# A change to a kernel

A Trainium2 kernel in raw Bass. Each change is traced through the code before it is run; then its result is given, and at the end why.

## The inputs

From the reference program:

~~~python
kernel_name = 'mk_metaformer_d4_conv_nchw384_r4_38385e'
~~~

The reference program's inputs, by name, type and shape:

~~~text
x: float32 [16, 96, 16, 16]
L0_conv_w_large: float32 [96, 1, 13, 13]
L0_conv_w_small: float32 [96, 1, 3, 3]
L0_conv_g_l: float32 [96]
L0_conv_b_l: float32 [96]
L0_conv_m_l: float32 [96]
L0_conv_v_l: float32 [96]
L0_conv_g_s: float32 [96]
L0_conv_b_s: float32 [96]
L0_conv_m_s: float32 [96]
L0_conv_v_s: float32 [96]
L0_conv_g_i: float32 [96]
L0_conv_b_i: float32 [96]
L0_conv_m_i: float32 [96]
L0_conv_v_i: float32 [96]
L0_ffn_gate_w: float32 [96, 4]
L0_ffn_gate_b: float32 [4]
L0_ffn_w1: float32 [4, 96, 384]
L0_ffn_b1: float32 [4, 384]
L0_ffn_w2: float32 [4, 384, 96]
L0_ffn_b2: float32 [4, 96]
L1_conv_Wq: float32 [96, 24]
L1_conv_q_scale: float32 [96]
L1_conv_q_bias: float32 [96]
L1_conv_Wk: float32 [96, 96]
L1_conv_k_scale: float32 [96]
L1_conv_k_bias: float32 [96]
L1_conv_Wv: float32 [192, 96]
L1_conv_v_scale: float32 [192]
L1_conv_v_bias: float32 [192]
L1_conv_Wp: float32 [24, 192]
L1_conv_p_scale: float32 [24]
L1_conv_p_bias: float32 [24]
L1_conv_Wo: float32 [96, 24]
L1_conv_o_scale: float32 [96]
L1_conv_o_bias: float32 [96]
L1_ffn_gate_w: float32 [96, 4]
L1_ffn_gate_b: float32 [4]
L1_ffn_w1: float32 [4, 96, 384]
L1_ffn_b1: float32 [4, 384]
L1_ffn_w2: float32 [4, 384, 96]
L1_ffn_b2: float32 [4, 96]
L2_conv_w_v: float32 [96, 1, 3, 3]
L2_conv_b_v: float32 [96]
L2_conv_w_q: float32 [96, 1, 3, 3]
L2_conv_b_q: float32 [96]
L2_conv_w_k: float32 [96, 1, 3, 3]
L2_conv_b_k: float32 [96]
L2_conv_w_off1: float32 [96, 1, 3, 3]
L2_conv_b_off1: float32 [96]
L2_conv_ln_g: float32 [96]
L2_conv_ln_b: float32 [96]
L2_conv_w_off2: float32 [2, 96]
L2_conv_w_out: float32 [96, 96]
L2_ffn_gate_w: float32 [96, 4]
L2_ffn_gate_b: float32 [4]
L2_ffn_w1: float32 [4, 96, 384]
L2_ffn_b1: float32 [4, 384]
L2_ffn_w2: float32 [4, 384, 96]
L2_ffn_b2: float32 [4, 96]
L3_conv_wq_dw: float32 [96, 1, 3, 3]
L3_conv_wq_bn_g: float32 [96]
L3_conv_wq_bn_b: float32 [96]
L3_conv_wq_bn_m: float32 [96]
L3_conv_wq_bn_v: float32 [96]
L3_conv_wq_pw: float32 [128, 96]
L3_conv_wkv_dw: float32 [96, 1, 3, 3]
L3_conv_wkv_bn_g: float32 [96]
L3_conv_wkv_bn_b: float32 [96]
L3_conv_wkv_bn_m: float32 [96]
L3_conv_wkv_bn_v: float32 [96]
L3_conv_wkv_pw: float32 [256, 96]
L3_conv_wo: float32 [96, 128]
L3_conv_bo: float32 [96]
L3_ffn_W1: float32 [384, 96]
L3_ffn_b1: float32 [384]
L3_ffn_W2: float32 [96, 384]
L3_ffn_b2: float32 [96]
~~~

## The kernel

This version passes the check below. Parts that the changes do not touch are left out, as marked.

~~~python
from contextlib import ExitStack
import numpy as np
import concourse.bass as bass
from concourse import mybir
F32 = mybir.dt.float32
F32R = mybir.dt.float32r
ALU = mybir.AluOpType
ACT = mybir.ActivationFunctionType
AX = mybir.AxisListType
P = 128
C = 96
CB = C + 1
NI = 16
SIDE = 16
PIX = SIDE * SIDE
NT = NI * PIX // P
# ... lines 17 to 19 left out
NG = C // GC
NE, HID = 4, 4 * C
KC = HID // P
GT = 4
GW = GT * P
HEADS, KD, DH = 6, 16, 32
# ... lines 26 to 30 left out
def wait(eng, sem, count):
    if isinstance(count, int) and count <= 0:
        return
    eng.wait_ge(sem, count)
class Chain:
    def __init__(self, eng, sem, start=0):
        self.eng, self.sem, self.start, self.n = eng, sem, start, 0
    def sync(self, ins):
        ins.then_inc(self.sem, 1)
        self.n += 1
        self.eng.wait_ge(self.sem, self.start + self.n)
def layernorm_stats(dve, chain, tiles, stats, mean, var, eps, rows=P):
    n = len(tiles)
    for j, tile in enumerate(tiles):
        last = dve.bn_stats(stats[0:rows, j, :], tile)
    chain.sync(last)
    s = stats[0:rows, 0:n, :]
    dve.tensor_tensor(mean[0:rows, 0:n], s[:, :, 1], s[:, :, 4], ALU.subtract)
    chain.sync(dve.tensor_tensor(var[0:rows, 0:n], s[:, :, 2], s[:, :, 5], ALU.add))
    dve.scalar_tensor_tensor(out=mean[0:rows, 0:n], in0=mean[0:rows, 0:n], scalar=0.25,
                             in1=mean[0:rows, 0:n], op0=ALU.mult, op1=ALU.mult)
    chain.sync(dve.tensor_scalar(var[0:rows, 0:n], var[0:rows, 0:n], 1.0 / C, eps, ALU.mult, ALU.add))
    chain.sync(dve.tensor_tensor(var[0:rows, 0:n], var[0:rows, 0:n], mean[0:rows, 0:n], ALU.add))
def layernorm_apply(dve, chain, tiles, outs, stats, mean, rstd, rows=P):
    n = len(tiles)
    s = stats[0:rows, 0:n, :]
    chain.sync(dve.tensor_tensor(mean[0:rows, 0:n], s[:, :, 1], s[:, :, 4], ALU.add))
    chain.sync(dve.tensor_scalar(mean[0:rows, 0:n], mean[0:rows, 0:n], 0.5, None, ALU.mult))
    for j, (tile, out) in enumerate(zip(tiles, outs)):
        last = dve.tensor_scalar(out, tile, mean[0:rows, j:j + 1], rstd[0:rows, j:j + 1],
                                 ALU.subtract, ALU.mult)
    return last
# ... lines 63 to 65 left out
    def sb(self, name, shape, dtype=F32):
        return self.ctx.enter_context(self.nc.sbuf_tensor(f"{self.tag}_{name}", shape, dtype))
# ... lines 68 to 76 left out
        sp.dma_start(t[tuple(slice(None) for _ in t.shape)], A[f"{name}_{n}"]).then_inc(T["moe_in"][n], 16)
# ... lines 78 to 85 left out
class WeightWork:
    def __init__(self, s, T, bank):
        self.T, self.bank = T, bank
        self.w1, self.w2 = T["l3_w1"], T["l3_w2"]
# ... lines 90 to 119 left out
    def dve_centre(self, dve, chain):
        w1, w2, mu = self.w1, self.w2, self.mu
# ... lines 122 to 127 left out
        for k in range(KC):
            part = self.w2_groups(k)
# ... lines 130 to 137 left out
    def dve_binarise(self, dve, chain):
        w1, w2f, sg = self.w1, self.w2f, self.sg
# ... lines 140 to 144 left out
def l0_conv(nc, T, A):
    with ExitStack() as ctx:
        s = Scope(nc, ctx, "l0c")
        x0 = T["X"]
        xn = s.sb("xn", [P, 2, C, SIDE])
        xt = s.sb("xt", [P, NG, NI, SIDE])
# ... lines 151 to 159 left out
        mhalf = s.sb("mhalf", [P, 3 * NG])
        stats = s.sb("stats", [P, NT, 6])
        mean = s.sb("mean", [P, NT])
        var = s.sb("var", [P, NT])
        rstd = s.sb("rstd", [P, NT])
        conv = s.sb("conv", [P, 2, PIX])
        back = x0[:, :, :].rearrange("p (h x) c -> p h x c", h=2)
        tp = [s.psum(f"tp{i}", [P, 512]) for i in range(2)]
# ... lines 168 to 173 left out
        dve_step, band_done, full_done, xn_done = (s.sem(n) for n in
            ("dve_step", "band_done", "full_done", "xn_done"))
        turned, xt_done, conv_done, conv_out, back_done, back_out = (s.sem(n) for n in
# ... lines 177 to 231 left out
        def _(dve):
# ... lines 233 to 236 left out
            tiles = [x0[:, t, :] for t in range(NT)]
# ... lines 238 to 280 left out
        def _(pe):
            ident = T["ident"]
# ... lines 283 to 292 left out
            def conv_group(g):
# ... lines 294 to 299 left out
                for n, r in enumerate(order):
                    d = r - KL // 2
                    lo, hi = max(0, -d), min(SIDE, SIDE - d)
# ... lines 303 to 320 left out
def moe(nc, T, A, layer):
    w1, w2, gw, b2 = T["moe"][layer]
    X, ident = T["X"], T["ident"]
    STEPS = NT // GT
    UPS = 4
    with ExitStack() as ctx:
# ... lines 327 to 329 left out
        xn = s.sb("xn", [P, GT, C])
        xt = s.sb("xt", [CB, 2, GW])
        xh = s.sb("xh", [CB, 2, GW], F32R)
        xl = s.sb("xl", [CB, 2, GW], F32R)
        hid = s.sb("hid", [P, NE * KC, GW])
        stats = s.sb("stats", [P, GT, 6])
        mean = s.sb("mean", [P, GT])
        var = s.sb("var", [P, GT])
        rstd = s.sb("rstd", [P, GT])
        mhalf = s.sb("mhalf", [P, GT])
# ... lines 340 to 346 left out
        up = [s.psum(f"up{i}", [P, 512]) for i in range(UPS)]
        tp = s.psum("tp", [P, 512])
        gp = s.psum("gp", [P, 512])
        dn = [s.psum(f"dn{i}", [P, 512]) for i in range(2)]
# ... lines 351 to 377 left out
        def _(pool):
# ... lines 379 to 383 left out
            def rstd_of(g):
                pool.wait_ge(var_done, g + 1)
                pool.tensor_tensor(rstd[:, :], var[:, :], mhalf[:, :], ALU.pow).then_inc(rstd_done, 1)
            def exp_of(g):
                pool.wait_ge(logit_done, g + 1)
                pool.tensor_tensor(prob[:, :, :], euler[:, :].rearrange("p (t e) -> p t e", e=NE),
                                   logit[:, :, :], ALU.pow).then_inc(exp_done, 1)
# ... lines 391 to 394 left out
        def _(dve):
            STATS, APPLY, GATES = 4, 2, 15
            EACH = STATS + APPLY + GATES + 2 * NE
            def stats_of(g, chain):
                layernorm_stats(dve, chain, [X[:, GT * g + j, :] for j in range(GT)], stats, mean, var, 1e-5)
                dve.sem_inc(var_done, 1)
            def apply_of(g, chain):
                wait(dve, rstd_done, g + 1)
                wait(dve, turned, g)
                layernorm_apply(dve, chain, [X[:, GT * g + j, :] for j in range(GT)],
                                [xn[:, j, :] for j in range(GT)], stats, mean, rstd).then_inc(xn_done, 1)
            def low_of(g, p):
                wait(dve, xt_done, g + 1)
                dve.tensor_tensor(xl[0:C, p, :], xt[0:C, p, :], xh[0:C, p, :].bitcast(F32), ALU.subtract
                                  ).then_inc(xl_done, 1)
            def gates_of(g, p, chain):
# ... lines 411 to 415 left out
                dve.sem_inc(logit_done, 1)
                dve.sem_inc(gates_read, 1)
# ... lines 418 to 448 left out
            def expert_sum(g, p, e, chain):
# ... lines 450 to 455 left out
                dve.sem_inc(added, 1)
# ... lines 457 to 484 left out
        def _(act):
            def gelus(g, e):
                for k in range(KC):
                    n = e * KC + k
                    if k == 0:
                        wait(act, down_done, NE * (g - 1) + e + 1)
                    wait(act, up_done, NE * KC * g + n + 1)
                    act.activation(hid[:, n, :], up[n % UPS][:, :], ACT.Gelu).then_inc(hid_done, 1)
            def turned_out(g, p):
                wait(act, turned, g + 1)
                act.activation(xh[0:C, p, :], tp[0:C, :], ACT.Copy)
                act.activation(xt[0:C, p, :], tp[0:C, :], ACT.Copy).then_inc(xt_done, 1)
            act.wait_ge(T["moe_in"][layer], 64)
            act.wait_ge(consts, 2)
            act.activation(xh[C:CB, :, :], xt[C:CB, :, :], ACT.Copy)
            act.activation(xl[C:CB, :, :], xt[C:CB, :, :], ACT.Copy, scale=0.0)
            act.activation(expert(w1h, 0), expert(w1, 0), ACT.Copy).then_inc(w_high, 1)
            turned_out(0, 0)
            for e in range(1, NE):
                act.activation(expert(w1h, e), expert(w1, e), ACT.Copy).then_inc(w_high, 1)
# ... lines 505 to 515 left out
        def _(pe):
            def turn(g):
                wait(pe, xn_done, g + 1)
                wait(pe, xt_done, g)
                for j in range(GT):
                    last = pe.transpose(tp[0:C, j * P:(j + 1) * P], xn[:, j, :], ident[:, :])
                last.then_inc(turned, 1)
            def gates(g, p):
                wait(pe, xt_done, g + 1)
# ... lines 525 to 529 left out
            def ups(g, p, e):
                if e == 0:
                    wait(pe, xl_done, g + 1)
                for k in range(KC):
                    n = e * KC + k
                    wait(pe, hid_done, NE * KC * g + n - UPS + 1)
                    bank = up[n % UPS][:, :]
                    pe.matmul(bank, w1h[:, n, :], xh[:, p, :], start=True, stop=False)
                    pe.matmul(bank, w1l[:, n, :], xh[:, p, :], start=False, stop=False)
                    pe.matmul(bank, w1h[:, n, :], xl[:, p, :], start=False, stop=True).then_inc(up_done, 1)
            def downs(g, e):
                wait(pe, hid_done, NE * KC * g + (e + 1) * KC)
                wait(pe, added, NE * g + e - 1)
                for j in range(GT):
                    for k in range(KC):
                        n = e * KC + k
                        last = pe.matmul(dn[e % 2][:, j * C:(j + 1) * C], hid[:, n, j * P:(j + 1) * P], w2[:, n, :],
                                         start=(k == 0), stop=(k == KC - 1))
                last.then_inc(down_done, 1)
# ... lines 549 to 567 left out
def l1_attention(nc, T, A):
    X, ident = T["X"], T["ident"]
# ... lines 570 to 574 left out
    with ExitStack() as ctx:
# ... lines 576 to 580 left out
        w2 = s.sb("w2", [C, 2, C])
        pbx = s.sb("pbx", [DS, CT + 1])
        xn = s.sb("xn", [P, 2, 2, P])
# ... lines 584 to 596 left out
        stats = s.sb("stats", [P, NT, 6])
        diff = s.sb("diff", [P, NT])
        mean = s.sb("mean", [P, NT])
        var = s.sb("var", [P, NT])
        rstd = s.sb("rstd", [P, NT])
        mhalf = s.sb("mhalf", [P, NT])
# ... lines 603 to 611 left out
        S = {n: s.sem(n) for n in names}
# ... lines 613 to 616 left out
        def operand(kind, b, h):
            g, lo = h // 2, KS3 * (h % 2)
# ... lines 619 to 621 left out
        def _(pool):
            pool.memset(mhalf[:, :], -0.5).then_inc(S["consts"], 1)
            pool.memset(vs[:, :, :, :], 1.0).then_inc(S["vs_ones"], 1)
            pool.wait_ge(S["consts"], 1)
            def rstd_of(n, part):
                pool.wait_ge(S["var_done"], n + 1)
                pool.tensor_tensor(rstd[:, part], var[:, part], mhalf[:, part], ALU.pow).then_inc(S["rstd_done"], 1)
            rstd_of(0, slice(0, FIRST))
            def twice(b):
                wait(pool, S["xn_in"], b + 1)
                wait(pool, S["x_low"], b - 1)
                pool.tensor_copy(xn[:, b % 2, :, C:CT], xn[:, b % 2, :, C - DS:C]).then_inc(S["xn_done"], 1)
# ... lines 634 to 652 left out
        def _(dve):
            chain = Chain(dve, S["dve_step"])
            def ln_stats(lo, hi):
# ... lines 656 to 658 left out
                part = slice(lo, hi)
# ... lines 660 to 667 left out
                dve.sem_inc(S["var_done"], 1)
            def ln_apply(b):
                wait(dve, S["rstd_done"], 1 + (2 * b >= FIRST) + (2 * b >= SECOND))
# ... lines 671 to 768 left out
        def _(act):
            def tokens_out(b):
                wait(act, S["tok_in"], b + 1)
                wait(act, S["unit_in"], 3 * (b - RX2 + 1))
                wait(act, S["y_in"], b - RX + 1)
                act.activation(xs[:, b % RX2, :], m3[:, 0:PIX], ACT.Copy)
                act.activation(xi[:, b % RX, :], m3[:, 0:PIX], ACT.Copy).then_inc(S["x_high"], 1)
            def unit_high(b, n):
                wait(act, S["unit_in"], 3 * b + n + 1)
                wait(act, S["unit_done"], 3 * (b - 1) + n + 1)
                act.activation(high[:, n, :], unit_bank[n][:, :], ACT.Copy).then_inc(S["unit_high"], 1)
            def maxima_high(b):
                wait(act, S["nm_in"], b + 1)
                wait(act, S["nm_done"], b)
                act.activation(nmh[:, :], m3[:, 0:PIX], ACT.Copy).then_inc(S["nm_high"], 1)
# ... lines 784 to 804 left out
            act.activation(wh[:, :, :, :].rearrange("p a g n -> p (a g n)"),
                           wqk[:, :, :, :].rearrange("p a g n -> p (a g n)"), ACT.Copy).then_inc(S["w_high"], 1)
# ... lines 807 to 827 left out
        def _(pe):
# ... lines 829 to 834 left out
            def turn_tokens(b):
                wait(pe, S["xn_done"], b + 1)
# ... lines 837 to 977 left out
def l2_sample(nc, T, A, R):
    X, ident = T["X"], T["ident"]
    Q, K, V = R["Q"], R["K"], R["V"]
    TAPS = KS * KS
    with ExitStack() as ctx:
# ... lines 983 to 985 left out
        xn = s.sb("xn", [P, 2, C])
# ... lines 987 to 989 left out
        on = s.sb("on", [P, C])
# ... lines 991 to 997 left out
        stats = s.sb("stats", [P, 2, 6])
        mean = s.sb("mean", [P, 2])
        var = s.sb("var", [P, 2])
        rstd = s.sb("rstd", [P, 2])
# ... lines 1002 to 1005 left out
        mhalf = s.sb("mhalf", [P, 2])
        tp, qp, kp, op, fp, gp, vp, sp_ = (s.psum(n, [P, 512]) for n in
# ... lines 1008 to 1012 left out
        S = {n: s.sem(n) for n in names}
        block = ctx.enter_context(nc.Block())
        @block.gpsimd
        def _(pool):
# ... lines 1017 to 1019 left out
            pool.memset(mhalf[:, :], -0.5).then_inc(S["consts"], 1)
            pool.wait_ge(S["consts"], 1)
            pool.memset(diag[C:P, :, :, :], 0.0).then_inc(S["consts"], 1)
            pool.wait_ge(S["consts"], 2)
            def tokens_rstd(b):
                wait(pool, S["var_done"], b + 1)
                pool.tensor_tensor(rstd[:, :], var[:, :], mhalf[:, :], ALU.pow).then_inc(S["rstd_done"], 1)
# ... lines 1027 to 1046 left out
        def _(dve):
            def ln_stats(b, chain):
                layernorm_stats(dve, chain, [X[:, 2 * b + t, :] for t in range(2)], stats, mean, var, 1e-6)
                dve.sem_inc(S["var_done"], 1)
            def ln_apply(b, chain):
                wait(dve, S["rstd_done"], b + 1)
                wait(dve, S["turned"], b)
                layernorm_apply(dve, chain, [X[:, 2 * b + t, :] for t in range(2)], [xn[:, t, :] for t in range(2)],
                                stats, mean, rstd).then_inc(S["xn_done"], 1)
# ... lines 1056 to 1066 left out
            def body(b, p, last):
# ... lines 1068 to 1070 left out
                for t in range(1, TAPS):
# ... lines 1072 to 1076 left out
                    if t == TAPS_A:
# ... lines 1078 to 1082 left out
                        dve.sem_inc(S["ovar_done"], 1)
# ... lines 1084 to 1095 left out
            dve.wait_ge(S["consts"], 1)
# ... lines 1097 to 1107 left out
        def _(act):
            def tokens_out(b, p):
                wait(act, S["turned"], b + 1)
                wait(act, S["k_in"], b - 1)
                wait(act, S["val_done"], b - 1)
                act.activation(xp[0:C, p, 1:SIDE + 1, 1:SIDE + 1],
                               tp[0:C, 0:PIX].rearrange("c (y x) -> c y x", x=SIDE), ACT.Copy
                               ).then_inc(S["xp_done"], 1)
            def first_tap(b, p):
                wait(act, S["xp_done"], b + 1)
                wait(act, S["vt_in"], b - 1)
                act.activation(val[:, p, :].rearrange("c (y x) -> c y x", x=SIDE), xp[0:C, p, 0:SIDE, 0:SIDE],
                               ACT.Identity, scale=taps[:, 3, 0:1], bias=bias[:, 3:4]).then_inc(S["tap_done"], 1)
            def sampled_out(b):
                wait(act, S["smp_in"], b + 1)
                act.activation(V[:, b, :], sp_[0:C, 0:KPIX], ACT.Copy).then_inc(S["smp_out"], 1)
# ... lines 1124 to 1152 left out
            act.wait_ge(S["consts"], 1)
# ... lines 1154 to 1158 left out
        def _(pe):
            def turn(b):
                wait(pe, S["xn_done"], b + 1)
                wait(pe, S["xp_done"], b)
                for t in range(2):
                    ins = pe.transpose(tp[0:C, t * P:(t + 1) * P], xn[:, t, :], ident[:, :])
                ins.then_inc(S["turned"], 1)
# ... lines 1166 to 1186 left out
            def body(b, p, last):
# ... lines 1188 to 1195 left out
                pe.transpose(fp[:, 0:C], off[:, :], ident[0:C, 0:C]).then_inc(S["on_in"], 1)
# ... lines 1197 to 1201 left out
                pe.transpose(fp[0:C, 0:P], on[:, :], ident[:, :]).then_inc(S["og_in"], 1)
# ... lines 1203 to 1211 left out
            pe.wait_ge(S["consts"], 2)
# ... lines 1213 to 1215 left out
def l2_mix(nc, T, A, R):
    X, ident = T["X"], T["ident"]
    Q, K, V = R["Q"], R["K"], R["V"]
    with ExitStack() as ctx:
# ... lines 1220 to 1229 left out
        at = s.sb("at", [HG * KP, 2, N3 * QP])
# ... lines 1231 to 1236 left out
        S = {n: s.sem(n) for n in names}
# ... lines 1238 to 1292 left out
        def _(act):
# ... lines 1294 to 1296 left out
            def scores_out(b, p):
                wait(act, S["at_in"], b + 1)
                wait(act, S["o_in"], b - 1)
                act.activation(at[:, p, :], ap_[p][0:HG * KP, 0:N3 * QP], ACT.Copy).then_inc(S["at_out"], 1)
# ... lines 1301 to 1373 left out
QG = 5
GI = NI // QG
TG = GI * PIX // P
QB, Q_EPS = 128.0, 1e-5
def l3_conv(nc, T, A):
    X, ident = T["X"], T["ident"]
    TAPS = KS * KS
    VW = INNER + INNER + C
    with ExitStack() as ctx:
# ... lines 1383 to 1389 left out
        xn = s.sb("xn", [P, 2, C])
# ... lines 1391 to 1403 left out
        stats = s.sb("stats", [P, 2, 6])
        mean = s.sb("mean", [P, 2])
        var = s.sb("var", [P, 2])
        rstd = s.sb("rstd", [P, 2])
        mhalf = s.sb("mhalf", [P, 2])
        tp, qp, cp, kv0, kv1, pp, zp, yp = (s.psum(n, [P, 512]) for n in
# ... lines 1410 to 1415 left out
        S = {n: s.sem(n) for n in names}
# ... lines 1417 to 1426 left out
        def _(pool):
            pool.memset(xp[:, :, :, :], 0.0)
            pool.memset(ones[:, :], 1.0)
            pool.memset(mhalf[:, :], -0.5).then_inc(S["consts"], 1)
            pool.wait_ge(S["consts"], 1)
            pool.memset(diag[C:P, :, :], 0.0).then_inc(S["consts"], 1)
            pool.wait_ge(S["consts"], 2)
            pool.wait_ge(S["v_eps"], 1)
            pool.tensor_tensor(inv[:, :], shift[:, :], mhalf[0:C, :], ALU.pow).then_inc(S["bn_pow"], 1)
            with pool.Fori(0, NI) as b:
                pool.wait_ge(S["var_done"], b + 1)
                pool.tensor_tensor(rstd[:, :], var[:, :], mhalf[:, :], ALU.pow).then_inc(S["rstd_done"], 1)
                pool.wait_ge(S["xn_done"], b + 1)
# ... lines 1440 to 1445 left out
        def _(dve):
            def ln_stats(b, chain):
                layernorm_stats(dve, chain, [X[:, 2 * b + t, :] for t in range(2)], stats, mean, var, 1e-6)
                dve.sem_inc(S["var_done"], 1)
            def ln_apply(b, chain):
                wait(dve, S["rstd_done"], b + 1)
                wait(dve, S["turned"], b)
                layernorm_apply(dve, chain, [X[:, 2 * b + t, :] for t in range(2)], [xn[:, t, :] for t in range(2)],
                                stats, mean, rstd).then_inc(S["xn_done"], 1)
# ... lines 1455 to 1469 left out
            def body(b, p, last):
# ... lines 1471 to 1478 left out
                dve.sem_inc(S["qt_out"], 1)
# ... lines 1480 to 1496 left out
                dve.tensor_tensor(z[:, :, :].rearrange("p t c -> p (t c)"), pp[:, INNER:3 * INNER],
                                  prod[:, :, :].rearrange("p t c -> p (t c)"), ALU.subtract).then_inc(S["z_out"], 1)
# ... lines 1499 to 1501 left out
            dve.sem_inc(S["v_eps"], 1)
# ... lines 1503 to 1510 left out
            for t in range(TAPS):
                ins = dve.tensor_scalar(diag[0:C, t, :], ident[0:C, 0:C], taps[:, 0, t:t + 1], None, ALU.mult)
# ... lines 1513 to 1519 left out
            dve.tensor_reduce(dtot[:, :], dsum[:, :, :, :].rearrange("p b t h -> p (b t h)"), AX.X, ALU.add
                              ).then_inc(S["tot_done"], 1)
            dve.wait_ge(S["y_out"], NI)
            last = Chain(dve, S["dve_step"], base + (NI - 1) * EACH + LAST)
# ... lines 1524 to 1529 left out
        def _(act):
            def tokens_out(b, p):
                wait(act, S["turned"], b + 1)
                wait(act, S["yq_in"], b - 1)
                wait(act, S["ykv_done"], b - 1)
                act.activation(xp[0:C, p, 1:SIDE + 1, 1:SIDE + 1],
                               tp[0:C, 0:PIX].rearrange("c (y x) -> c y x", x=SIDE), ACT.Copy
                               ).then_inc(S["xp_done"], 1)
            def first_tap(b, p):
                wait(act, S["xp_done"], b + 1)
                wait(act, S["kv_in"], b)
                act.activation(ykv[:, :].rearrange("c (y x) -> c y x", x=SIDE), xp[0:C, p, 0:SIDE, 0:SIDE],
                               ACT.Identity, scale=taps[:, 1, 0:1], bias=shift[:, 1:2]).then_inc(S["tap_done"], 1)
            def queries_out(b):
# ... lines 1544 to 1546 left out
                act.activation(q[:, :], tp[:, 0:PIX], ACT.Copy).then_inc(S["q_out"], 1)
            def kv_out(b):
                wait(act, S["kv_in"], b + 1)
                wait(act, S["z_out"], b)
                for t, bank in enumerate((kv0, kv1)):
                    act.activation(kv[:, t, :], bank[:, 0:2 * INNER], ACT.Copy)
                for t, bank in enumerate((kv0, kv1)):
                    ins = act.activation(vw[:, 2 * b + t, :], bank[:, 2 * INNER:VW], ACT.Copy)
                ins.then_inc(S["kv_out"], 1)
            def z_turned(b):
                wait(act, S["zt_in"], b + 1)
                act.activation(zt[:, :, :].rearrange("p t n -> p (t n)"), zp[:, 0:2 * P], ACT.Copy, scale=L3_SCALE
                               ).then_inc(S["zt_out"], 1)
            def body(b, p, last):
                kv_out(b)
                if not last:
                    tokens_out(b + 1, 1 - p)
# ... lines 1564 to 1569 left out
            tokens_out(0, 0)
# ... lines 1571 to 1575 left out
        def _(pe):
            def turn(b):
                wait(pe, S["xn_done"], b + 1)
                wait(pe, S["q_out"], b)
                for t in range(2):
                    ins = pe.transpose(tp[0:C, t * P:(t + 1) * P], xn[:, t, :], ident[:, :])
                ins.then_inc(S["turned"], 1)
# ... lines 1583 to 1591 left out
            def queries(b):
                wait(pe, S["yq_out"], b + 1)
                pe.matmul(tp[:, 0:PIX], wq[:, :], yq[:, :], start=True, stop=True).then_inc(S["q_in"], 1)
# ... lines 1595 to 1599 left out
            def keys_values(b):
                wait(pe, S["ykv_done"], b + 1)
                wait(pe, S["kv_out"], b)
                for t, bank in enumerate((kv0, kv1)):
# ... lines 1604 to 1619 left out
            def turn_z(b):
                wait(pe, S["z_out"], b + 1)
                wait(pe, S["zt_out"], b)
                for t in range(2):
                    ins = pe.transpose(zp[:, t * P:(t + 1) * P], z[:, t, :], ident[:, :])
# ... lines 1625 to 1628 left out
                for t in range(2):
                    ins = pe.matmul(yp[:, t * C:(t + 1) * C], zt[:, t, :], wo[:, :], start=True, stop=True)
                ins.then_inc(S["y_in"], 1)
            def body(b, p, last):
                first = isinstance(b, int) and b == 0
                keys_values(b)
                if not last:
                    turn(b + 1)
                if not first:
                    turn_z(b - 1)
                keys_by_values(b)
                if not last:
                    conv_q(b + 1, 1 - p)
                if not first:
                    project(b - 1)
                queries_by_ktv(b)
                if not last:
                    queries(b + 1)
            pe.matmul(pp[0:C, 0:C], wvt[:, :], wo[:, :], start=True, stop=True).then_inc(S["vw_in"], 1)
            turn(0)
            pe.wait_ge(S["diag_done"], 1)
            pe.wait_ge(S["consts"], 2)
            pe.wait_ge(S["vw_out"], 1)
            conv_q(0, 0)
            queries(0)
            images(pe, body)
            turn_z(NI - 1)
            project(NI - 1)
            pe.wait_ge(S["tot_done"], 1)
            pe.matmul(pp[:, 0:1], ones[:, :], dtot[:, :], start=True, stop=True).then_inc(S["m0_in"], 1)
def l3_ffn(nc, T, A, out):
    X, ident = T["X"], T["ident"]
# ... lines 1661 to 1856 stand in the diff
        T = {"X": s.sb("X", [P, NT, C]), "ident": s.sb("ident", [P, P])}
        T["scratch"] = nc.dram_tensor("conv_scratch", [NT * P, C], F32).ap()
        T["moe"] = [(s.sb(f"w1_{n}", [CB, NE * KC, P]), s.sb(f"w2_{n}", [P, NE * KC, C]),
                     s.sb(f"gw_{n}", [CB, NE]), s.sb(f"b2_{n}", [P, NE, C])) for n in range(3)]
        for name in LATE:
            shape = list(A[name].shape)
            T[name] = s.sb(name, [C, 2 * INNER + C] if name == "l3_wkv" else shape)
        T["late_in"] = s.sem("late_in")
        T["stored"] = [s.sem(f"stored{h}") for h in range(2)]
        T["reread"] = [s.sem(f"reread{h}") for h in range(2)]
        T["moe_in"] = [s.sem(f"moe_in{n}") for n in range(3)]
        before = nc.snapshot_sems()
        l0_conv(nc, T, A)
        moe(nc, T, A, 0)
        l1_attention(nc, T, A)
        moe(nc, T, A, 1)
        nc.clear_and_free_semaphores(nc.allocated_since(before))
        nc.all_engine_barrier()
        l2_conv(nc, T, A)
        moe(nc, T, A, 2)
        l3_conv(nc, T, A)
        l3_ffn(nc, T, A, out)
def layouts(v):
    f = np.float32
    v = {k: np.asarray(a) for k, a in v.items()}
    x = v["x"]
    A = {"ident": np.eye(P, dtype=f)}
    A["x_rows"] = np.ascontiguousarray(
        np.transpose(x.reshape(2, 8, C, SIDE, SIDE), (1, 3, 0, 4, 2)).reshape(P, NT, C))
    def band(w):
        k = w.shape[-1]
        out = np.zeros((GC, SIDE, NG, k, SIDE), f)
# ... lines 1889 to 1902 left out
    for n in range(3):
        g = lambda name: v[f"L{n}_ffn_{name}"]
        w1 = np.concatenate([np.transpose(g("w1"), (1, 0, 2)).reshape(C, NE * HID), g("b1").reshape(1, -1)])
        A[f"w1_{n}"] = w1.reshape(CB, NE * KC, P)
        A[f"w2_{n}"] = np.ascontiguousarray(
            np.transpose(g("w2").reshape(NE * KC, P, C), (1, 0, 2)))
        A[f"gw_{n}"] = np.concatenate([g("gate_w"), g("gate_b").reshape(1, -1)])
        A[f"b2_{n}"] = np.ascontiguousarray(np.broadcast_to(g("b2")[None], (P, NE, C)))
# ... lines 1911 to 1924 left out
    scale = np.ones((P, 2, HEADS * KD), f)
    scale[0:CT] = np.stack([c["q_scale"], c["k_scale"]])
    A["l1_sqk"] = stacked(scale)
# ... lines 1928 to 1938 left out
    A["l1_sv"] = np.broadcast_to(c["v_scale"][None], (C, HEADS * DH))
# ... lines 1940 to 1943 left out
    A["l1_so"] = np.broadcast_to(c["o_scale"][None], (C, C))
# ... lines 1945 to 1952 left out
    A["l2_ref"] = np.broadcast_to(ref[None], (P, 2, KPIX))
    px, py = np.arange(P) % SIDE, np.arange(P) // SIDE
# ... lines 1955 to 1963 left out
    A["l3_bo"] = np.broadcast_to(c["bo"][None], (P, C))
    A["l3_mask"] = np.repeat(np.eye(L3H, dtype=f), L3D, axis=0)
    A["l3_w1"] = np.concatenate([v["L3_ffn_W1"].T, v["L3_ffn_b1"][None]])
    A["l3_w2"] = np.transpose(v["L3_ffn_W2"].T.reshape(KC, P, C), (1, 0, 2))
    A["l3_b2"] = np.broadcast_to(v["L3_ffn_b2"][None], (P, C))
    return {k: np.ascontiguousarray(a) for k, a in A.items()}
def kernel(**inputs):
# ... lines 1971 to 1975 left out
    out = nc.dram_tensor("out_tokens", (P, NT, C), F32, kind="ExternalOutput").ap()
    build(nc, A, out)
    y = run_bass_kernel_spmd(nc, [arrays], core_ids=[0]).results[0]["out_tokens"]
    return np.ascontiguousarray(y.reshape(P, NI, 2, C).transpose(1, 3, 2, 0).reshape(NI, C, SIDE, SIDE))
~~~

## The check

Each version is built for the chip and then run in the instruction-level simulator with its race detector on. The run must end, and the outputs must be finite and agree with the reference within bounds. A version can fail by a data race, a semaphore race, a deadlock, NaN or inf, wrong values, a read of memory that it has not written, or a refusal by the build. The simulator fills memory that was never written with NaN and refuses most reads of bytes that still belong to an earlier tile.

## Change 1, to the kernel above

~~~diff
--- before.py
+++ after.py
@@ -1661,196 +1661,254 @@
     TOKS = TG * P
     MS = 2 * KC
     UPS = 3
+    QT = QG * TG
+    MID = 2 * TG + 8
     with ExitStack() as ctx:
         s = Scope(nc, ctx, "l3f")
         w1, w2, b2 = T["l3_w1"], T["l3_w2"], T["l3_b2"]
         inv_qb = s.sb("inv_qb", [2, P])
-        xn = s.sb("xn", [P, TG, C])
-        xt = s.sb("xt", [CB, TOKS])
+        xn = s.sb("xn", [P, 2, TG, C])
+        xt = s.sb("xt", [CB, 2, TOKS])
         hid = s.sb("hid", [P, 2, KC, TOKS])
-        y = s.sb("y", [P, TG, C])
+        y = s.sb("y", [P, 2, TG, C])
         amax = s.sb("amax", [P, 2 * KC])
         bmax = s.sb("bmax", [P, 2])
         top = s.sb("top", [2, 1])
         tops = s.sb("tops", [2, 2])
+        gsum = s.sb("gsum", [P, 2])
+        over = s.sb("over", [P, 2])
+        under = s.sb("under", [P, 2])
         gam = s.sb("gam", [P, 2])
-        stats = s.sb("stats", [P, TG, 6])
-        mean = s.sb("mean", [P, TG])
-        var = s.sb("var", [P, TG])
-        rstd = s.sb("rstd", [P, TG])
-        mhalf = s.sb("mhalf", [P, TG])
+        stats = s.sb("stats", [P, QT, 6])
+        diff = s.sb("diff", [P, QT])
+        mean = s.sb("mean", [P, QT])
+        var = s.sb("var", [P, QT])
+        rstd = s.sb("rstd", [P, QT])
+        mhalf = s.sb("mhalf", [P, QT])
         tp = [s.psum(f"tp{i}", [P, 512]) for i in range(2)]
         dn = [s.psum(f"dn{i}", [P, 512]) for i in range(2)]
         up = [s.psum(f"up{i}", [P, 512]) for i in range(UPS)]
         gp = s.psum("gp", [P, 512])
-        names = ("consts", "var_done", "rstd_done", "dve_step",
+        names = ("consts", "var_done", "rstd_done", "dve_step", "xn_first",
                  "xn_done", "turned", "xt_done", "up_in", "up_max", "up_out", "max_done", "max_in", "top_done",
-                 "top_in", "gam_done", "clipped", "hid_done", "down_in", "y_read", "y_done", "stored")
+                 "top_in", "gam_done", "gam_new", "clipped", "hid_done", "down_in", "y_read", "y_done", "stored0",
+                 "stored1", "tail")
         S = {n: s.sem(n) for n in names}
         block = ctx.enter_context(nc.Block())
         LIM = float(np.float32(QB - Q_EPS))
         TB = TOKS - 512
+        BATCHES = ((0, TG), (TG, 2 * TG), (2 * TG, QT))
         @block.sync
         def _(sp):
+            sp.dma_start(out[:, QT:NT, :], X[:, QT:NT, :]).then_inc(S["tail"], 16)
             for g in range(QG):
                 sp.wait_ge(S["y_done"], g + 1)
-                sp.dma_start(out[:, TG * g:TG * (g + 1), :], y[:, :, :]).then_inc(S["stored"], 16)
-            sp.dma_start(out[:, TG * QG:NT, :], X[:, TG * QG:NT, :]).then_inc(S["stored"], 16)
-            sp.wait_ge(S["stored"], 16 * (QG + 1))
+                sp.dma_start(out[:, TG * g:TG * (g + 1), :], y[:, g % 2, :, :]).then_inc(S[f"stored{g % 2}"], 16)
+            sp.wait_ge(S["tail"], 16)
+            sp.wait_ge(S["stored0"], 16 * ((QG + 1) // 2))
+            sp.wait_ge(S["stored1"], 16 * (QG // 2))
         @block.gpsimd
         def _(pool):
             pool.memset(inv_qb[:, :], 1.0 / QB)
             pool.memset(mhalf[:, :], -0.5).then_inc(S["consts"], 1)
             pool.wait_ge(S["consts"], 1)
-            with pool.Fori(0, QG) as g:
-                pool.wait_ge(S["var_done"], g + 1)
-                pool.tensor_tensor(rstd[:, :], var[:, :], mhalf[:, :], ALU.pow).then_inc(S["rstd_done"], 1)
+            pool.memset(xt[C:CB, :, :], 1.0).then_inc(S["consts"], 1)
+            pool.wait_ge(S["consts"], 2)
+            def rstd_of(n):
+                part = slice(*BATCHES[n])
+                pool.wait_ge(S["var_done"], n + 1)
+                pool.tensor_tensor(rstd[:, part], var[:, part], mhalf[:, part], ALU.pow).then_inc(S["rstd_done"], 1)
+            def normalise(g):
+                pool.wait_ge(S["rstd_done"], min(g, 2) + 1)
+                wait(pool, S["turned"], g - 1)
+                for j in range(TG):
+                    n = TG * g + j
+                    ins = pool.tensor_scalar(xn[:, g % 2, j, :], X[:, n, :], mean[:, n:n + 1], rstd[:, n:n + 1],
+                                             ALU.subtract, ALU.mult)
+                ins.then_inc(S["xn_done"], 1)
+            rstd_of(0)
+            rstd_of(1)
+            normalise(1)
+            rstd_of(2)
+            for g in range(2, QG):
+                normalise(g)
         @block.vector
         def _(dve):
-            def ln(g, chain):
-                tiles = [X[:, TG * g + j, :] for j in range(TG)]
-                layernorm_stats(dve, chain, tiles, stats, mean, var, 1e-5)
+            chain = Chain(dve, S["dve_step"])
+            def sums(lo, hi):
+                for n in range(lo, hi):
+                    last = dve.bn_stats(stats[:, n, :], X[:, n, :])
+                return last
+            def variances(n):
+                part = slice(*BATCHES[n])
+                d, m, v, st = diff[:, part], mean[:, part], var[:, part], stats[:, part, :]
+                dve.tensor_tensor(d, st[:, :, 1], st[:, :, 4], ALU.subtract)
+                dve.tensor_tensor(m, st[:, :, 1], st[:, :, 4], ALU.add)
+                chain.sync(dve.tensor_tensor(v, st[:, :, 2], st[:, :, 5], ALU.add))
+                dve.scalar_tensor_tensor(out=d, in0=d, scalar=0.25, in1=d, op0=ALU.mult, op1=ALU.mult)
+                dve.tensor_scalar(m, m, 0.5, None, ALU.mult)
+                chain.sync(dve.tensor_scalar(v, v, 1.0 / C, 1e-5, ALU.mult, ALU.add))
+                chain.sync(dve.tensor_tensor(v, v, d, ALU.add))
                 dve.sem_inc(S["var_done"], 1)
-                wait(dve, S["rstd_done"], g + 1)
-                wait(dve, S["turned"], g)
-                layernorm_apply(dve, chain, tiles, [xn[:, j, :] for j in range(TG)], stats, mean, rstd
-                                ).then_inc(S["xn_done"], 1)
-            def up_maxima(g, ms):
-                for m in ms:
+            def normalise_first():
+                wait(dve, S["rstd_done"], 1)
+                for n in range(TG):
+                    ins = dve.tensor_scalar(xn[:, 0, n, :], X[:, n, :], mean[:, n:n + 1], rstd[:, n:n + 1],
+                                            ALU.subtract, ALU.mult)
+                ins.then_inc(S["xn_first"], 1)
+            def up_maxima(g):
+                for m in range(MS):
                     wait(dve, S["up_in"], MS * g + m + 1)
                     dve.tensor_reduce(amax[:, m:m + 1], up[m % UPS][:, 0:(512, TB)[m % 2]], AX.X, ALU.max,
                                       apply_absolute_value=True).then_inc(S["up_max"], 1)
-            def up_maximum(g, chain):
                 wait(dve, S["up_max"], MS * (g + 1))
                 chain.sync(dve.tensor_reduce(bmax[:, 0:1], amax[:, :], AX.X, ALU.max))
-            def factors(g, chain):
-                wait(dve, S["max_in"], g + 1)
+            def results(g):
+                wait(dve, S["down_in"], g + 1)
+                wait(dve, S[f"stored{g % 2}"], 16 * (g // 2))
+                for h, (lo, n) in enumerate(((0, 4), (4, 2))):
+                    ins = dve.tensor_tensor(y[:, g % 2, lo:lo + n, :],
+                                            dn[h][:, 0:n * C].rearrange("p (t c) -> p t c", c=C),
+                                            b2[:, :].unsqueeze(1).broadcast_to([P, n, C]), ALU.add)
+                chain.sync(ins)
+                dve.sem_inc(S["y_read"], 1)
+                yf = y[:, g % 2, :, :].rearrange("p t c -> p (t c)")
+                chain.sync(dve.tensor_reduce(bmax[:, 1:2], yf, AX.X, ALU.max, apply_absolute_value=True))
+            def factors(f):
+                wait(dve, S["max_in"], f + 1)
                 chain.sync(dve.tensor_reduce(top[:, :], gp[0:2, 0:P], AX.X, ALU.max))
                 chain.sync(dve.tensor_scalar(tops[:, :], ident[0:2, 0:2], top[:, 0:1], None, ALU.mult))
                 dve.sem_inc(S["top_done"], 1)
-                wait(dve, S["top_in"], g + 1)
-                chain.sync(dve.tensor_scalar(gam[:, :], gp[:, P:P + 2], Q_EPS / QB, None, ALU.add))
+                wait(dve, S["top_in"], f + 1)
+                chain.sync(dve.tensor_scalar(gsum[:, :], gp[:, P:P + 2], Q_EPS / QB, None, ALU.add))
                 dve.sem_inc(S["gam_done"], 1)
-                chain.sync(dve.reciprocal(gam[:, :], gam[:, :]))
-            def clip(g, chain):
+                wait(dve, S["hid_done"], KC * min(f, QG))
+                dve.tensor_scalar(over[:, :], gsum[:, :], LIM, None, ALU.mult)
+                dve.tensor_scalar(under[:, :], gsum[:, :], -LIM, None, ALU.mult)
+                chain.sync(dve.reciprocal(gam[:, :], gsum[:, :]))
+                dve.sem_inc(S["gam_new"], 1)
+            def clip(g):
                 wait(dve, S["up_out"], MS * (g + 1))
-                h = hid[:, g % 2, :, :]
-                def scale(k):
-                    return dve.tensor_scalar(h[:, k, :], h[:, k, :], gam[:, 0:1], LIM, ALU.mult, ALU.min)
-                scale(0)
                 for k in range(KC):
-                    if k + 1 < KC:
-                        chain.sync(scale(k + 1))
-                    dve.tensor_scalar(h[:, k, :], h[:, k, :], -LIM, None, ALU.max).then_inc(S["clipped"], 1)
-            yf = y[:, :, :].rearrange("p t c -> p (t c)")
-            def results(g, chain):
-                wait(dve, S["down_in"], g + 1)
-                wait(dve, S["stored"], 16 * g)
-                for h, (lo, n) in enumerate(((0, 4), (4, 2))):
-                    ins = dve.tensor_tensor(y[:, lo:lo + n, :], dn[h][:, 0:n * C].rearrange("p (t c) -> p t c", c=C),
-                                            b2[:, :].unsqueeze(1).broadcast_to([P, n, C]), ALU.add)
-                chain.sync(ins)
-                dve.sem_inc(S["y_read"], 1)
-                chain.sync(dve.tensor_reduce(bmax[:, 1:2], yf, AX.X, ALU.max, apply_absolute_value=True))
-            def add_results(g, chain):
-                chain.sync(dve.tensor_scalar(yf, yf, gam[:, 1:2], LIM, ALU.mult, ALU.min))
+                    h = hid[:, g % 2, k, :]
+                    dve.tensor_scalar(h, h, over[:, 0:1], under[:, 0:1], ALU.min, ALU.max
+                                      ).then_inc(S["clipped"], 1)
+            def add_results(g):
+                yf = y[:, g % 2, :, :].rearrange("p t c -> p (t c)")
                 x = X[:, TG * g:TG * (g + 1), :].rearrange("p t c -> p (t c)")
-                dve.scalar_tensor_tensor(out=yf, in0=yf, scalar=-LIM, in1=x, op0=ALU.max, op1=ALU.add
+                chain.sync(dve.tensor_scalar(yf, yf, over[:, 1:2], under[:, 1:2], ALU.min, ALU.max))
+                dve.scalar_tensor_tensor(out=yf, in0=yf, scalar=gam[:, 1:2], in1=x, op0=ALU.mult, op1=ALU.add
                                          ).then_inc(S["y_done"], 1)
-            dve.memset(xt[C:CB, :], 1.0)
-            dve.memset(bmax[:, :], 0.0)
-            chain = Chain(dve, S["dve_step"])
-            ln(0, chain)
-            ln(1, chain)
-            up_maxima(0, range(MS))
-            up_maximum(0, chain)
+            chain.sync(sums(0, TG))
+            variances(0)
+            chain.sync(sums(TG, 2 * TG))
+            variances(1)
+            normalise_first()
+            chain.sync(dve.memset(bmax[:, :], 0.0))
+            sums(2 * TG, MID)
+            up_maxima(0)
             dve.sem_inc(S["max_done"], 1)
-            for g in range(QG):
-                factors(g, chain)
-                clip(g, chain)
-                if g > 0:
-                    add_results(g - 1, chain)
-                if g + 1 < QG:
-                    up_maxima(g + 1, range(UPS))
-                if g + 2 < QG:
-                    ln(g + 2, chain)
-                results(g, chain)
-                if g + 1 < QG:
-                    up_maxima(g + 1, range(UPS, MS))
-                    up_maximum(g + 1, chain)
+            factors(0)
+            clip(0)
+            chain.sync(sums(MID, QT))
+            variances(2)
+            for i in range(QG):
+                if i >= 1:
+                    results(i - 1)
+                if i + 1 < QG:
+                    up_maxima(i + 1)
                 dve.sem_inc(S["max_done"], 1)
-            factors(QG, chain)
-            add_results(QG - 1, chain)
+                factors(i + 1)
+                if i + 1 < QG:
+                    clip(i + 1)
+                if i >= 1:
+                    add_results(i - 1)
+            results(QG - 1)
+            dve.sem_inc(S["max_done"], 1)
+            factors(QG + 1)
+            add_results(QG - 1)
         @block.scalar
         def _(act):
             def tokens_out(g):
                 wait(act, S["turned"], g + 1)
-                wait(act, S["up_in"], MS * g)
-                act.activation(xt[0:C, 0:512], tp[0][0:C, :], ACT.Copy)
-                act.activation(xt[0:C, 512:TOKS], tp[1][0:C, 0:TB], ACT.Copy).then_inc(S["xt_done"], 1)
+                wait(act, S["up_in"], MS * (g - 1))
+                act.activation(xt[0:C, g % 2, 0:512], tp[0][0:C, :], ACT.Copy)
+                act.activation(xt[0:C, g % 2, 512:TOKS], tp[1][0:C, 0:TB], ACT.Copy).then_inc(S["xt_done"], 1)
             def ups_out(g):
                 for m in range(MS):
                     wait(act, S["up_max"], MS * g + m + 1)
                     k, lo, n = m // 2, 512 * (m % 2), (512, TB)[m % 2]
                     act.activation(hid[:, g % 2, k, lo:lo + n], up[m % UPS][:, 0:n], ACT.Copy
                                    ).then_inc(S["up_out"], 1)
-            tokens_out(0)
-            ups_out(0)
-            for g in range(QG):
-                if g + 1 < QG:
-                    tokens_out(g + 1)
+            def gelus(g):
+                wait(act, S["gam_new"], g + 1)
                 for k in range(KC):
                     wait(act, S["clipped"], KC * g + k + 1)
                     h = hid[:, g % 2, k, :]
-                    act.activation(h, h, ACT.Gelu).then_inc(S["hid_done"], 1)
-                if g + 1 < QG:
-                    ups_out(g + 1)
+                    act.activation(h, h, ACT.Gelu, scale=gam[:, 0:1]).then_inc(S["hid_done"], 1)
+            tokens_out(0)
+            ups_out(0)
+            tokens_out(1)
+            gelus(0)
+            for i in range(QG - 1):
+                ups_out(i + 1)
+                if i + 2 < QG:
+                    tokens_out(i + 2)
+                gelus(i + 1)
         @block.tensor
         def _(pe):
-            def top_in(g):
-                wait(pe, S["max_done"], g + 1)
-                wait(pe, S["gam_done"], g)
+            def top_in(f):
+                wait(pe, S["max_done"], f + 1)
+                wait(pe, S["gam_done"], f)
                 pe.matmul(gp[0:2, 0:P], bmax[:, :], ident[:, :], start=True, stop=True).then_inc(S["max_in"], 1)
-            def top_out(g):
-                wait(pe, S["top_done"], g + 1)
+            def top_out(f):
+                wait(pe, S["top_done"], f + 1)
                 pe.matmul(gp[:, P:P + 2], inv_qb[:, :], tops[:, :], start=True, stop=True).then_inc(S["top_in"], 1)
             def turn(g):
-                wait(pe, S["xn_done"], g + 1)
+                if g == 0:
+                    wait(pe, S["xn_first"], 1)
+                else:
+                    wait(pe, S["xn_done"], g)
                 wait(pe, S["xt_done"], g)
                 for j in range(TG):
-                    ins = pe.transpose(tp[j // 4][0:C, (j % 4) * P:(j % 4 + 1) * P], xn[:, j, :], ident[:, :])
+                    ins = pe.transpose(tp[j // 4][0:C, (j % 4) * P:(j % 4 + 1) * P], xn[:, g % 2, j, :], ident[:, :])
                 ins.then_inc(S["turned"], 1)
-            def ups(g, ms):
+            def ups(g):
                 wait(pe, S["xt_done"], g + 1)
-                for m in ms:
+                for m in range(MS):
                     wait(pe, S["up_out"], MS * g + m - UPS + 1)
                     k, lo, n = m // 2, 512 * (m % 2), (512, TB)[m % 2]
-                    pe.matmul(up[m % UPS][:, 0:n], w1[:, k * P:(k + 1) * P], xt[:, lo:lo + n], start=True, stop=True
-                              ).then_inc(S["up_in"], 1)
-            def downs(g):
-                wait(pe, S["y_read"], g)
-                for k in range(KC):
-                    wait(pe, S["hid_done"], KC * g + k + 1)
-                    for j in range(TG):
-                        ins = pe.matmul(dn[j // 4][:, (j % 4) * C:(j % 4 + 1) * C],
-                                        hid[:, g % 2, k, j * P:(j + 1) * P], w2[:, k, :],
-                                        start=(k == 0 and j % 4 == 0),
-                                        stop=(k == KC - 1 and j in (3, TG - 1)))
-                ins.then_inc(S["down_in"], 1)
-            pe.wait_ge(S["consts"], 1)
+                    pe.matmul(up[m % UPS][:, 0:n], w1[:, k * P:(k + 1) * P], xt[:, g % 2, lo:lo + n],
+                              start=True, stop=True).then_inc(S["up_in"], 1)
+            def downs(g, k):
+                if k == 0:
+                    wait(pe, S["y_read"], g)
+                wait(pe, S["hid_done"], KC * g + k + 1)
+                for j in range(TG):
+                    ins = pe.matmul(dn[j // 4][:, (j % 4) * C:(j % 4 + 1) * C],
+                                    hid[:, g % 2, k, j * P:(j + 1) * P], w2[:, k, :],
+                                    start=(k == 0 and j % 4 == 0),
+                                    stop=(k == KC - 1 and j in (3, TG - 1)))
+                if k == KC - 1:
+                    ins.then_inc(S["down_in"], 1)
+            pe.wait_ge(S["consts"], 2)
             turn(0)
-            ups(0, range(MS))
-            for g in range(QG):
-                top_in(g)
-                top_out(g)
-                if g + 1 < QG:
-                    turn(g + 1)
-                    ups(g + 1, range(UPS))
-                downs(g)
-                if g + 1 < QG:
-                    ups(g + 1, range(UPS, MS))
-            top_in(QG)
-            top_out(QG)
+            ups(0)
+            turn(1)
+            top_in(0)
+            top_out(0)
+            for i in range(QG):
+                if i + 1 < QG:
+                    ups(i + 1)
+                if i + 2 < QG:
+                    turn(i + 2)
+                downs(i, 0)
+                top_in(i + 1)
+                downs(i, 1)
+                top_out(i + 1)
+                downs(i, 2)
+            top_in(QG + 1)
+            top_out(QG + 1)
 def build(nc, A, out):
     with ExitStack() as ctx:
         s = Scope(nc, ctx, "all")
~~~

### Trace

1. The hunk, in order.
 - Names: QT = 30 and MID = 20 are added. xn, xt and y gain a second slot. gsum, over, under and diff are new, and stats, mean, var, rstd and mhalf widen to 30.
 - Semaphores: xn_first, gam_new, stored0, stored1 and tail are new; stored is gone.
 - SP: the tail store moves first, and y stores alternate semaphores.
 - Pool: it sets the ones row of xt, computes rstd in three batches, and normalises groups 1 to 4.
 - DVE: batched statistics, group 0 normalised here, clip bounds over and under, results one stage later.
 - ACT: xt slots, and Gelu with scale=gam.
 - PE: turn runs two groups ahead, downs is split by k, and top_in and top_out run up to QG+1.

2. Constants. GI = 16//5 = 3, TG = 6, TOKS = 768, TB = 256, KC = 3, MS = 6, UPS = 3. BATCHES are 0:6, 6:12 and 12:30. PSUM is still tp 2, dn 2, up 3, gp 1, which is eight banks. SBUF growth is about 9 KiB per partition (xn 2304, xt 3072, y 2304, small arrays the rest). The block's largest array, hid, is 18432 bytes, so this is small.

3. Statistics. sums(0,6) is chain-synced. In variances, d and m are issued before the synced v write, then `chain.sync(... v, v, 1.0 / C ...)`, then v+d. DVE is strict FIFO by the Trainium skill's PSUM page, and the chained wait on the later instruction stands after d and m. The formula matches the old one: var/C + eps + 0.25·d², mean = 0.5·sum. `sums(2 * TG, MID)` has no sync of its own, but `chain.sync(sums(MID, QT))` precedes variances(2). Closed.

4. Could Pool read mean or rstd early? normalise(1) waits rstd_done>=2. rstd_of(1) ran after var_done>=2, so mean[6:12] is final. Groups 2 to 4 use min(g,2)+1 = 3, which covers columns 12:30. The DVE's variances(2) and normalise(1) touch disjoint columns, 12:30 and 6:12. Group 0 on DVE waits rstd_done>=1. Every read column is written first.

5. xn, tp and xt slots. normalise(g) waits `turned, g - 1`; for g = 2 that is 1, so turn(0) has finished reading slot 0; for g = 4 it is 3, so turn(2) is done. turn(g) waits xn_done>=g (Pool counts from group 1) and xt_done>=g, so ACT has read tp. tokens_out(g) waits up_in>=6(g-1): g = 2 gives 6 (ups(0) done), g = 4 gives 18 (ups(2) done). Row 96 of both xt slots is set by Pool under the second consts increment, and PE waits for 2. The start partition 96 is a quadrant boundary. xn_first has DVE as its only producer and xn_done only Pool, so no mixed increments meet one wait.

6. Does ACT overwrite hid while PE reads it? ups_out(2) writes slot 0, last read by downs(0). Its only printed wait is up_max>=13 and up. Those increments come from up_maxima(2), issued at i = 1 after results(0), which waits down_in>=1. That comes from the last matmul of downs(0,2), and matmuls complete in program order. For ups_out(4), results(2) waits down_in>=3. The ordering runs through DVE and holds.

7. Factors and column meaning. Factor f carries up maximum f in column 0 and y maximum f-2 in column 1. At i = 1: results(0), up_maxima(2), factors(2), clip(2), add_results(0). At i = 4 no up maximum is made, so column 0 is stale but unused, and results(3) supplies column 1. The final factors(6) serves add_results(4). max_done reaches 1, then 6 after the loop, then 7; top_in(6) asks for 7. Before any results, bmax column 1 is the synced memset 0, so gsum = 1e-5/128 and its reciprocal is finite.

8. bmax and gp reuse. The next bmax write follows factors(f), which waited max_in>=f+1, so the matmul read is over. top_in(f) waits gam_done>=f, so DVE has left gp before PE writes the bank again. top_out waits top_done. No concurrent access to gp.

9. gam, over and under are single buffers; can factors overwrite gam while Gelu reads it? `wait(dve, S["hid_done"], KC * min(f, QG))`: f = 1 asks for 3, f = 4 asks for 12, f = 6 asks for 15, so every earlier Gelu is complete. ACT waits gam_new>=g+1 before Gelu. over and under are read by DVE only, and the chained waits stand between their old readers and new writes. A per-partition scale pointer is an allowed ACTIVATE operand by the Trainium skill's ScalarE page.

10. Values. The old path was min/max of h·gam against ±LIM; now h is bounded by ±LIM·gsum and multiplied by gam = 1/gsum, inside Gelu or in the last add. gsum is positive, so the two agree up to rounding.

11. Liveness. First trip: turn(0), tokens_out(0), ups(0), up_maxima(0) and ups_out(0) advance together through up_in, up_max and up_out. turn(1) needs only normalise(1). Then top_in(0), factors(0), clip(0), gelus(0).
 At i = 0, PE ups(1) needs xt_done 2, which ACT gives before gelus(0); its m = 3 needs up_out 7, from ups_out(1) after gelus(0) and up_maxima(1). turn(2) needs variances(2), issued before DVE's loop. downs(0,0) needs hid_done 1, top_in(1) needs max_done 2, and downs(0,1) needs hid_done 2. factors(1) needs gelus(0), already enabled by clip(0).
 At i = 2, results(1) needs downs(1,2), which follows top_out(2), answered by factors(2) of i = 1. downs(2,0) needs y_read 2 from results(1), ahead of up_maxima(3). At i = 4, downs(4) needs y_read 4 from results(3), issued before factors(5). No cycle appears.

12. y and the stores. results(2) asks stored0>=16, results(3) stored1>=16, results(4) stored0>=32; each semaphore therefore has one store in flight. The end waits 48, 32 and 16. The tail stores X[:, 30:32], not written in this block, to an out region no other store touches.

13. downs interleaved with gp matmuls: the dn groups remain open, but the skill's PSUM page confines a start's clearing to its own bank and quadrants, and gp is another bank. y_read guards dn reuse.

14. Weighing. The riskiest access is ACT refilling hid, closed by results' `wait(dve, S["down_in"], g + 1)` ahead of up_maxima; next is gam under Gelu, closed by the hid_done wait. No fault stands in the printed lines, and the forecast is a pass, with slight doubt left for unprinted allocation totals.

Verdict before the run: it passes the check (chance of passing: 90 in 100).

### Result

The version passed the check. It also gave the right result on a Trainium2 chip.

## Why change 1 passed

A near version failed with a data race:

~~~text
RaceCondition: Serialization hazard (Pool instruction with Q7 core 6 writing SBUF partitions 96-111 then Pool instruction with Q7 core 0 writing SBUF partitions 96-111): the earlier instruction is Pool instruction #200 and engine Pool is only synchronized with Pool instructions through #199 when the current instruction issues; two Q7 cores both reading, or both writing, the same 16 SBUF partitions at the same time can corrupt data and hang the Pool engine (seen on trn2 hardware). Make the Pool engine wait for the earlier instruction's completion before it issues the current one.
Earlier instruction:
[cut]
~~~

From that version to this one:

~~~diff
--- before.py
+++ after.py
@@ -1692,6 +1692,6 @@
         names = ("consts", "var_done", "rstd_done", "dve_step", "xn_first",
                  "xn_done", "turned", "xt_done", "up_in", "up_max", "up_out", "max_done", "max_in", "top_done",
-                 "top_in", "gam_done", "gam_new", "clipped", "hid_done", "down_in", "y_read", "y_done", "stored",
-                 "tail")
+                 "top_in", "gam_done", "gam_new", "clipped", "hid_done", "down_in", "y_read", "y_done", "stored0",
+                 "stored1", "tail")
         S = {n: s.sem(n) for n in names}
         block = ctx.enter_context(nc.Block())
@@ -1704,13 +1704,15 @@
             for g in range(QG):
                 sp.wait_ge(S["y_done"], g + 1)
-                sp.dma_start(out[:, TG * g:TG * (g + 1), :], y[:, g % 2, :, :]).then_inc(S["stored"], 16)
+                sp.dma_start(out[:, TG * g:TG * (g + 1), :], y[:, g % 2, :, :]).then_inc(S[f"stored{g % 2}"], 16)
             sp.wait_ge(S["tail"], 16)
-            sp.wait_ge(S["stored"], 16 * QG)
+            sp.wait_ge(S["stored0"], 16 * ((QG + 1) // 2))
+            sp.wait_ge(S["stored1"], 16 * (QG // 2))
         @block.gpsimd
         def _(pool):
-            pool.memset(mhalf[:, :], -0.5)
             pool.memset(inv_qb[:, :], 1.0 / QB)
+            pool.memset(mhalf[:, :], -0.5).then_inc(S["consts"], 1)
+            pool.wait_ge(S["consts"], 1)
             pool.memset(xt[C:CB, :, :], 1.0).then_inc(S["consts"], 1)
-            pool.wait_ge(S["consts"], 1)
+            pool.wait_ge(S["consts"], 2)
             def rstd_of(n):
                 part = slice(*BATCHES[n])
@@ -1764,5 +1766,5 @@
             def results(g):
                 wait(dve, S["down_in"], g + 1)
-                wait(dve, S["stored"], 16 * (g - 1))
+                wait(dve, S[f"stored{g % 2}"], 16 * (g // 2))
                 for h, (lo, n) in enumerate(((0, 4), (4, 2))):
                     ins = dve.tensor_tensor(y[:, g % 2, lo:lo + n, :],
@@ -1890,5 +1892,5 @@
                 if k == KC - 1:
                     ins.then_inc(S["down_in"], 1)
-            pe.wait_ge(S["consts"], 1)
+            pe.wait_ge(S["consts"], 2)
             turn(0)
             ups(0)
~~~

The place most easily broken is the start of the Pool block. `pool.memset(xt[C:CB, :, :], 1.0)` starts at partition 96, while the memset in front of it writes `mhalf` over all 128 partitions. Q7 cores are counted from an operand's start partition, so core 0 serves partitions 96-111 for `xt` and core 6 serves them for `mhalf`. The message gives the rule: two Q7 cores writing the same 16 partitions need the Pool engine to wait for the earlier instruction's completion. It goes by partitions, so different tensors do not help. The Trainium skill's GPSIMD page agrees that consecutive Pool instructions are no barrier between the cores.

Here `pool.memset(mhalf[:, :], -0.5).then_inc(S["consts"], 1)` and `pool.wait_ge(S["consts"], 1)` stand before the `xt` memset. The near version had no wait there. Its message, as printed, does not name the tensors, but the printed lines leave one pair in this block that fits and that the diff parts with a wait: the full-height `mhalf` memset (core 6) followed by the `xt` memset (core 0). In that version `inv_qb`, which covers partitions 0-1, stood between the `mhalf` and `xt` memsets.

The second wait, `pool.wait_ge(S["consts"], 2)`, orders the `xt` memset before the full-height `rstd` work. The near version already had a wait at that place, with count 1. Its shared `stored` semaphore was also replaced; the message says nothing about that.

The trace in hindsight. The deciding lines are only grazed: step 5 notes that Pool sets row 96 of `xt` "under the second consts increment" and that the start partition 96 is a quadrant boundary, but it never asks which Q7 cores write partitions 96-111 in the two neighbouring memsets, nor quotes `pool.wait_ge(S["consts"], 1)`. Step 12, "each semaphore therefore has one store in flight", closes the real risk in the y stores, and steps 6 and 9 close the `hid` and `gam` reuse. Step 14 ranks `hid` first and omits the Pool start. The slight doubt in step 14 about unprinted allocation totals is settled by the pass.

To carry over. When a change adds a Pool instruction whose operand starts at a partition other than its neighbour's, work out which Q7 core serves each 16 partitions in both, and look for a Pool wait on the earlier one's completion, even when the tensors differ.
